# The DRAM-to-DRAM copy of the remaining residual rows into the output, on the sync engine's queue

A Trainium2 kernel in raw Bass, reviewed for correctness before it was run.

## The reference

~~~python
import numpy as np
import jax
import jax.numpy as jnp
def _softmax(x, axis=-1):
    return jax.nn.softmax(x, axis=axis)
def _gelu(x):
    return jax.nn.gelu(x, approximate=True)
def _silu(x):
    return jax.nn.silu(x)
def _sigmoid(x):
    return jax.nn.sigmoid(x)
def _layernorm(x, axis=-1, eps=1e-05):
    m = jnp.mean(x, axis=axis, keepdims=True)
    v = jnp.var(x, axis=axis, keepdims=True)
    return (x - m) / jnp.sqrt(v + eps)
def _scatter_add(tgt, idx, src, axis=0):
    return tgt.at[idx].add(src)
def _segment_sum(src, seg, n):
    return jax.ops.segment_sum(src, seg, n)
kernel_name = 'mk_adaln_ffn_d1_seqx_r4_611d1b'
def setup_inputs(seed: int=0):
    np.random.seed(seed)
    _w = jnp.asarray
    def _rec_inputs():
        import jax
        import jax.numpy as jnp
        _rk = jax.random.key(seed)
        x = -7.109e-05 + 0.9999 * jax.random.normal(jax.random.fold_in(_rk, 1), (64, 64, 1024), jnp.float32)
        _lenS = 64 - jax.random.randint(jax.random.fold_in(_rk, 7), (64,), 0, max(1, 64 // 4) + 1, jnp.int32)
        _lenS2 = 64 - jax.random.randint(jax.random.fold_in(_rk, 8), (64,), 0, max(1, 64 // 4) + 1, jnp.int32)
        itok_B_0_15 = jax.random.randint(jax.random.fold_in(_rk, 11), (64,), 0, 16, jnp.int32)
        return (x, itok_B_0_15)
    x, itok_B_0_15 = _rec_inputs()
    def _L0_cond_setup():
        import jax, jax.numpy as jnp
        import numpy as np
        NUM_CONDITIONS = 16
        IN_CH = 64
        OUT_CH = 64
        B = 64
        T = 1024
        key = jax.random.key(seed)
        k_x, k_w, k_c = jax.random.split(key, 3)
        x = jax.random.normal(k_x, (B, IN_CH, T), dtype=jnp.float32)
        bound = float(np.sqrt(6.0 / IN_CH))
        weights = jax.random.uniform(k_w, (NUM_CONDITIONS, IN_CH, OUT_CH), dtype=jnp.float32, minval=-bound, maxval=bound)
        condition = jax.random.randint(k_c, (B,), 0, NUM_CONDITIONS, dtype=jnp.int64)
        return {'x': x, 'weights': weights, 'condition': condition}
    _L0_cond_all = _L0_cond_setup()
    _L0_cond_in = {k: v for k, v in _L0_cond_all.items() if k in ('weights',)}
    del _L0_cond_all
    def _L0_ffn_setup():
        import jax, jax.numpy as jnp
        import numpy as np
        TOP_K = 2
        key = jax.random.key(seed)
        k0, k1, k2 = jax.random.split(key, 3)
        B, S, D, H, E = (4, 512, 1024, 1024, 8)
        sc = 1.0 / np.sqrt(D).astype(np.float32)
        x = jax.random.normal(k0, (B, S, D), dtype=jnp.float32)
        W_gate = jax.random.normal(k1, (D, E), dtype=jnp.float32) * sc
        b_gate = jnp.zeros((E,), dtype=jnp.float32)
        W_e = jax.random.normal(k2, (E, D, H), dtype=jnp.float32) * sc
        b_e = jnp.zeros((E, H), dtype=jnp.float32)
        return {'x': x, 'W_gate': W_gate, 'b_gate': b_gate, 'W_e': W_e, 'b_e': b_e}
    _L0_ffn_all = _L0_ffn_setup()
    _L0_ffn_in = {k: v for k, v in _L0_ffn_all.items() if k in ('W_gate', 'b_gate', 'W_e', 'b_e')}
    del _L0_ffn_all
    return {'x': x, 'itok_B_0_15': itok_B_0_15, 'L0_cond_weights': _L0_cond_in['weights'], 'L0_ffn_W_gate': _L0_ffn_in['W_gate'], 'L0_ffn_b_gate': _L0_ffn_in['b_gate'], 'L0_ffn_W_e': _L0_ffn_in['W_e'], 'L0_ffn_b_e': _L0_ffn_in['b_e']}
def reference(x, itok_B_0_15, L0_cond_weights, L0_ffn_W_gate, L0_ffn_b_gate, L0_ffn_W_e, L0_ffn_b_e):
    import jax
    import jax.numpy as jnp
    def _L0_cond_ref(x, weights, condition):
        import jax, jax.numpy as jnp
        import numpy as np
        NUM_CONDITIONS = 16
        IN_CH = 64
        OUT_CH = 64
        B = 64
        T = 1024
        W = weights[condition]
        return jnp.einsum('bct,bcd->bdt', x, W)
    def _L0_ffn_ref(x, W_gate, b_gate, W_e, b_e):
        import jax, jax.numpy as jnp
        import numpy as np
        TOP_K = 2
        logits = x @ W_gate + b_gate
        _, top_idx = jax.lax.top_k(logits, TOP_K)
        y_all = jax.nn.relu(jnp.einsum('bsd,edh->bseh', x, W_e) + b_e)
        y = jnp.take_along_axis(y_all, top_idx[..., None], axis=2)
        return y.mean(axis=2)
    x = x + _L0_ffn_ref(_L0_cond_ref(x, L0_cond_weights, itok_B_0_15), L0_ffn_W_gate, L0_ffn_b_gate, L0_ffn_W_e, L0_ffn_b_e)
    return x
_drawn_inputs = setup_inputs
def setup_inputs(seed=0):
    import zlib
    import numpy as np
    out = dict(_drawn_inputs(seed))
    spreads = {'L0_ffn_b_gate': (0.0, 0.1), 'L0_ffn_b_e': (0.0, 0.1)}
    factors = {}
    for name, (base, spread) in spreads.items():
        noise = np.random.default_rng([zlib.crc32(name.encode()), seed]).standard_normal(out[name].shape)
        drawn = base * np.exp(spread * noise) if base else spread * noise
        out[name] = jnp.asarray(drawn.astype(out[name].dtype))
    for name, factor in factors.items():
        out[name] = (out[name] * factor).astype(out[name].dtype)
    return out
~~~

## The kernel before

This version passed the check below.

~~~python
from contextlib import ExitStack
import numpy as np
import concourse.bass as bass
from concourse import mybir
from concourse.alu_op_type import AluOpType as ALU
P = 128
F32, F32R, BF16 = mybir.dt.float32, mybir.dt.float32r, mybir.dt.bfloat16
I32, U32 = mybir.dt.int32, mybir.dt.uint32
ACTF = mybir.ActivationFunctionType
AX = mybir.AxisListType
BANK = 512
class Chain:
    def __init__(self, eng, sem):
        self.eng, self.sem, self.base, self.n = eng, sem, 0, 0
    def turn(self, base):
        self.base, self.n = base, 0
    def __call__(self, ins):
        self.n += 1
        ins.then_inc(self.sem, 1)
        self.eng.wait_ge(self.sem, self.base + self.n)
def build(nc, x, itok, cond_w, gate_w, gate_b, exp_w, exp_b, out, y_dram, table):
    B, C, D = x.shape
    NCOND = cond_w.shape[0]
    E, _, H = exp_w.shape
    TOK = B * C
    PAIR = P // C
    KD = D // P
    NH = H // BANK
    NTILE = TOK // P
    G = 4
    NG = NTILE // G
    STORED = 2
    TPE = TOK // P
    NT = 2 * TOK // P + E - 1
    NL = NT + 2
    COLS = E * TPE
    ACOLS = COLS + TPE + E
    RAW = 4
    HALF = RAW * H
    SURE = 2 * TOK // P
    x_rows = x.rearrange("b c t -> (b c) t")
    w_rows = exp_w.rearrange("e (k p) h -> (e k p) h", p=P)
    with ExitStack() as both:
        def sb(ctx, name, shape, dt=F32):
            return ctx.enter_context(nc.sbuf_tensor(name, shape, dt))
        def pb(ctx, name, shape, dt=F32):
            return ctx.enter_context(nc.psum_tensor(name, shape, dt))
        def sem(name):
            return both.enter_context(nc.semaphore(name))
        w_hi = sb(both, "w_hi", [P, 4 * HALF], F32R)
        w_lo = sb(both, "w_lo", [P, 4 * HALF], F32R)
        raw = sb(both, "raw", [P, RAW, H])
        rows = sb(both, "rows", [P, G, D])
        idx_g = sb(both, "idx_g", [P, 2], U32)
        ident = sb(both, "ident", [P, P])
        idx_all = sb(both, "idx_all", [P, ACOLS], U32)
        tile_e = sb(both, "tile_e", [1, NL], I32)
        tile_s = sb(both, "tile_s", [1, NL], I32)
        tiles_n = sb(both, "tiles_n", [1, 1], I32)
        tile_c = sb(both, "tile_c", [1, NL], I32)
        s_raw = [sem(f"s_raw{i}") for i in range(RAW)]
        s_dve = sem("s_dve")
        s_hi = sem("s_hi")
        s_split = sem("s_split")
        s_yg = [sem(f"s_yg{i}") for i in range(2)]
        s_ixg = sem("s_ixg")
        s_copy = sem("s_copy")
        s_sp = sem("s_sp")
        s_step = sem("s_step")
        def load_chunk(sp, row, k):
            sp.dma_start(raw[:, k % RAW, :], w_rows[bass.ds(row, P), :]).then_inc(s_raw[k % RAW], 16)
        def split_hi(act, h):
            for k in range(RAW):
                at = (h % 4) * HALF + k * H
                act.wait_ge(s_raw[k], h * 16 + 16)
                nc.scalar.copy(w_hi[:, bass.ds(at, H)], raw[:, k, :]).then_inc(s_hi, 1)
        def split_lo(dve, h):
            for k in range(RAW):
                at = (h % 4) * HALF + k * H
                dve.wait_ge(s_raw[k], h * 16 + 16)
                dve.wait_ge(s_hi, h * RAW + (k + 1))
                nc.vector.tensor_tensor(w_lo[:, bass.ds(at, H)], raw[:, k, :], w_hi[:, bass.ds(at, H)],
                                        ALU.subtract).then_inc(s_split, 1)
        def gather(pool, t, slot):
            c = pool.value_load(tile_c[0:1, bass.ds(t, 1)], min_val=0, max_val=ACOLS - 1)
            nc.gpsimd.tensor_copy(idx_g[:, slot:slot + 1], idx_all[:, bass.ds(c, 1)]).then_inc(s_ixg, 1)
            pool.wait_ge(s_ixg, t + 1)
            pool.sem_inc(s_step, 1)
            pool.indirect_dma_start(
                out=rows[:, slot, :], out_offset=None, in_=y_dram,
                in_offset=bass.IndirectOffsetOnAxis(ap=idx_g[:, slot:slot + 1], axis=0)
            ).then_inc(s_yg[slot], 16)
        with ExitStack() as ph:
            xs = rows
            ys = sb(ph, "ys", [P, G, D])
            bd = sb(ph, "bd", [P, G, P])
            cw = sb(ph, "cw", [P, NCOND, C])
            cond = sb(ph, "cond", [1, B], I32)
            wg = sb(ph, "wg", [P, KD, E])
            wg2 = sb(ph, "wg2", [P, KD, 2 * E], F32R)
            stack = sb(ph, "stack", [2 * E, E])
            LT = sb(ph, "LT", [2 * E, G * P])
            gb = sb(ph, "gb", [P, E])
            zero = raw[:, 0, :]
            warm = sb(ph, "warm", [1, 2])
            spare = raw[:, 1, 0:COLS].bitcast(U32)
            before = sb(ph, "before", [P, P], BF16)
            ones = sb(ph, "ones", [P, P], BF16)
            ones_f = sb(ph, "ones_f", [P, P])
            rev_i = sb(ph, "rev_i", [P, E], I32)
            rev = sb(ph, "rev", [P, E])
            it_i = sb(ph, "it_i", [1, NL], I32)
            it_f = sb(ph, "it_f", [1, NL])
            toks = sb(ph, "toks", [P, 2, G], U32)
            L = sb(ph, "L", [P, G, E])
            L2 = sb(ph, "L2", [P, G, E])
            eq = sb(ph, "eq", [P, G, E])
            top = sb(ph, "top", [P, G])
            w12 = sb(ph, "w12", [P, 2, G])
            oh = sb(ph, "oh", [P, 2, G, E])
            mask = sb(ph, "mask", [P, G, E], BF16)
            seen = sb(ph, "seen", [P, G + 1, E], BF16)
            picked = sb(ph, "picked", [P, 2, G, E])
            rank_f = sb(ph, "rank_f", [P, 2, G])
            rank = sb(ph, "rank", [P, 2, G], I32)
            rank_tile = sb(ph, "rank_tile", [P, 2, G], I32)
            rank_row = sb(ph, "rank_row", [P, 2, G], I32)
            col = sb(ph, "col", [P, 2, G])
            adr = sb(ph, "adr", [P, 2, 2, G], U32)
            cnt_f = sb(ph, "cnt_f", [1, E])
            cnt_i = sb(ph, "cnt_i", [1, E], I32)
            ntile_i = sb(ph, "ntile_i", [1, E], I32)
            ntile = sb(ph, "ntile", [1, E])
            base = sb(ph, "base", [1, E + 1])
            jump = sb(ph, "jump", [1, E])
            lists = cw[0:1, :, :].rearrange("p n c -> p (n c)")
            ge, gej = (lists[:, i * NL * (E - 1):(i + 1) * NL * (E - 1)].rearrange("p (t e) -> p t e", e=E - 1)
                       for i in range(2))
            sums = sb(ph, "sums", [1, 2, NL])
            halves = sb(ph, "halves", [1, NL])
            psY = [pb(ph, f"psY{i}", [P, D]) for i in range(2)]
            psT = pb(ph, "psT", [P, KD, P])
            psG = pb(ph, "psG", [P, BANK])
            psR = pb(ph, "psR", [P, BANK])
            ranks_at, sums_at = slice(0, G * E), slice(2 * G * E, 3 * G * E)
            def turned(w, g, s=None):
                at = w[:, bass.ds((g % 2) * (G * D) + 2 * HALF, G * D)].rearrange("p (k c) -> p k c", k=KD)
                return at if s is None else at[:, :, s * P:(s + 1) * P]
            s_xin = [sem(f"s_xin{i}") for i in range(G)]
            s_xout = [sem(f"s_xout{i}") for i in range(G)]
            s_yout = [sem(f"s_yout{i}") for i in range(G)]
            s_cw = sem("s_cw")
            s_gw = sem("s_gw")
            s_spare = sem("s_spare")
            s_const = sem("s_const")
            s_clr = sem("s_clr")
            s_bd0 = sem("s_bd0")
            s_bd = sem("s_bd")
            s_y = sem("s_y")
            s_yc = sem("s_yc")
            s_t = sem("s_t")
            s_thi = sem("s_thi")
            s_tc = sem("s_tc")
            s_gw2 = sem("s_gw2")
            s_g = sem("s_g")
            s_LT = sem("s_LT")
            s_u = sem("s_u")
            s_L = sem("s_L")
            s_mask = sem("s_mask")
            s_rank = sem("s_rank")
            s_rr = sem("s_rr")
            s_adr = sem("s_adr")
            s_sc = [sem(f"s_sc{i}") for i in range(2)]
            s_scd = sem("s_scd")
            s_tok = sem("s_tok")
            s_cnt = sem("s_cnt")
            s_list = sem("s_list")
            s_tab = sem("s_tab")
            with nc.Block() as block:
                @block.sync
                def _(sp):
                    def load(row, s):
                        sp.dma_start(xs[:, s, :], x_rows[bass.ds(row, P), :]).then_inc(s_xin[s], 16)
                    sp.dma_start(cond[:, :], itok).then_inc(s_cw, 16)
                    for i in range(PAIR):
                        sp.dma_start(cw[C * i:C * (i + 1), :, :],
                                     cond_w.rearrange("n c d -> c n d")).then_inc(s_cw, 16)
                    for s in range(G):
                        load(s * P, s)
                        if s == 0:
                            sp.dma_start(wg[:, :, :], gate_w.rearrange("(k p) e -> p k e", p=P)).then_inc(s_gw, 16)
                            sp.dma_start(gb[:, :], gate_b.partition_broadcast(P)).then_inc(s_gw, 16)
                    def turn(g):
                        for s in range(G + 2):
                            if s < STORED:
                                sp.wait_ge(s_xin[s], g * 16 + 16)
                                sp.dma_start(out[bass.ds((g * G + s) * P, P), :], xs[:, s, :]).then_inc(s_xout[s], 16)
                            r = s - 2
                            if r >= 0:
                                sp.wait_ge(s_y, (g * G + r + 1) + G)
                                if r < STORED:
                                    sp.wait_ge(s_xout[r], g * 16 + 16)
                                sp.sem_inc(s_sp, 1)
                                load(((g + 1) * G + r) * P, r)
                    with sp.Fori(0, NG - 1, 1) as g:
                        turn(g)
                    for s in range(STORED):
                        sp.wait_ge(s_xin[s], NG * 16)
                        sp.dma_start(out[((NG - 1) * G + s) * P:((NG - 1) * G + s + 1) * P, :],
                                     xs[:, s, :]).then_inc(s_xout[s], 16)
                    sp.wait_ge(s_spare, 48)
                    for k in range(RAW):
                        load_chunk(sp, k * P, k)
                    with sp.Fori(0, NG, 1) as i:
                        at = i * (G * P) + STORED * P
                        rest = (G - STORED) * P
                        sp.dma_start(out[bass.ds(at, rest), :], x_rows[bass.ds(at, rest), :]).then_inc(s_copy, 16)
                        sp.wait_ge(s_copy, i * 16 + 16)
                        sp.sem_inc(s_sp, 1)
                    for k in range(RAW, KD):
                        sp.wait_ge(s_split, k - RAW + 1)
                        load_chunk(sp, k * P, k)
                    for s in range(STORED):
                        sp.wait_ge(s_xout[s], 16 * NG)
                @block.gpsimd
                def _(pool):
                    own = Chain(pool, s_clr)
                    own(nc.gpsimd.memset(ident[:, :], 0.0))
                    nc.gpsimd.memset(ones[:, :], 1.0)
                    own(nc.gpsimd.memset(ones_f[:, :], 1.0))
                    nc.gpsimd.affine_select(out=ident[:, :], in_=ident[:, :], compare_op=ALU.not_equal, fill=1.0,
                                            base=0, pattern=[[-1, P]], channel_multiplier=1)
                    own(nc.gpsimd.affine_select(out=before[:, :], in_=ones_f[:, :], compare_op=ALU.is_gt, fill=0.0,
                                                base=0, pattern=[[1, P]], channel_multiplier=-1))
                    nc.gpsimd.iota(rev_i[:, :], pattern=[[-1, E]], base=E, channel_multiplier=0)
                    own(nc.gpsimd.iota(it_i[:, :], pattern=[[1, NL]], base=0, channel_multiplier=0))
                    pool.sem_inc(s_const, 1)
                    nc.gpsimd.iota(toks[:, :, :], pattern=[[G * P, 2], [P, G]], base=0, channel_multiplier=1)
                    nc.gpsimd.iota(spare, pattern=[[0, COLS]], base=TOK, channel_multiplier=1)
                    nc.gpsimd.iota(idx_all[:, :], pattern=[[0, ACOLS]], base=TOK, channel_multiplier=1)
                    own(nc.gpsimd.memset(zero, 0.0))
                    pool.sem_inc(s_scd, 2)
                    pool.dma_start(table.rearrange("(p c) o -> p (c o)", p=P), spare).then_inc(s_spare, 16)
                    pool.dma_start(y_dram[TOK:TOK + P, :], zero).then_inc(s_spare, 16)
                    pool.dma_start(out[TOK:TOK + P, :], zero).then_inc(s_spare, 16)
                    pool.wait_ge(s_spare, 48)
                    LAND = 16 * 2 * G
                    def turn(g, p, pairs):
                        pool.wait_ge(s_adr, g + 1)
                        pool.sem_inc(s_step, 1)
                        for r in range(2):
                            for s in range(G):
                                pool.indirect_dma_start(
                                    out=table, out_offset=bass.IndirectOffsetOnAxis(ap=adr[:, p, r, s:s + 1], axis=0),
                                    in_=toks[:, p, s:s + 1], in_offset=None).then_inc(s_sc[p], 16)
                        if pairs is not None:
                            pool.wait_ge(s_sc[1 - p], pairs * LAND)
                            pool.sem_inc(s_scd, 1)
                            nc.gpsimd.tensor_scalar(toks[:, 1 - p, :], toks[:, 1 - p, :], 2 * G * P, None,
                                                    ALU.add).then_inc(s_tok, 1)
                            pool.wait_ge(s_tok, g)
                    turn(0, 0, None)
                    turn(1, 1, 1)
                    with pool.Fori(1, NG // 2, 1) as i:
                        turn(i * 2, 0, i)
                        turn(i * 2 + 1, 1, i + 1)
                    pool.wait_ge(s_sc[1], NG // 2 * LAND)
                    pool.dma_start(idx_all[:, 0:COLS], table.rearrange("(p c) o -> p (c o)", p=P)).then_inc(s_tab, 16)
                    pool.wait_ge(s_tab, 16)
                    pool.wait_ge(s_list, 1)
                    pool.wait_ge(s_y, NTILE + G)
                    for s in range(G):
                        if s < STORED:
                            pool.wait_ge(s_xout[s], 16 * NG)
                        pool.wait_ge(s_yout[s], 16 * NG)
                    for t in range(2):
                        gather(pool, t, t)
                @block.tensor
                def _(pe):
                    pe.sem_inc(s_y, G)
                    pe.sem_inc(s_g, 2)
                    def product(g, s):
                        n = g * G + s
                        pe.wait_ge(s_xin[s], g * 16 + 16)
                        pe.wait_ge(s_bd, (n + 1) * PAIR)
                        pe.wait_ge(s_yc, n + 1)
                        for h in range(D // BANK):
                            last = nc.tensor.matmul(psY[s % 2][:, h * BANK:(h + 1) * BANK], bd[:, s, :],
                                                    xs[:, s, h * BANK:(h + 1) * BANK], start=True, stop=True)
                        last.then_inc(s_y, 1)
                    def transposes(g, s):
                        n = g * G + s
                        pe.wait_ge(s_yc, n + 3)
                        for k in range(KD):
                            if k % (KD // 2) == 0:
                                pe.wait_ge(s_tc, n * 2 + (k // (KD // 2) + 1))
                            last = nc.tensor.transpose(psT[:, k, :], ys[:, s, k * P:(k + 1) * P], ident[:, :])
                            if k % (KD // 2) == KD // 2 - 1:
                                last.then_inc(s_t, 1)
                    def gate(g, part):
                        if part == 0:
                            pe.wait_ge(s_LT, g + 1)
                            pe.wait_ge(s_tc, (g * G + G + 1) * 2)
                        for k in range(part * (KD // 2), (part + 1) * (KD // 2)):
                            nc.tensor.matmul(psG[0:2 * E, :], wg2[:, k, :], turned(w_hi, g)[:, k, :],
                                             start=(k == 0), stop=False, skip_group_check=True)
                            last = nc.tensor.matmul(psG[0:E, :], wg2[:, k, 0:E], turned(w_lo, g)[:, k, :],
                                                    start=False, stop=(k == KD - 1), skip_group_check=True)
                        if part == 1:
                            last.then_inc(s_g, 1)
                    def unstack(g):
                        pe.wait_ge(s_LT, g + 2)
                        pe.wait_ge(s_rr, g + 1)
                        for s in range(G):
                            at = sums_at.start + s * E
                            last = nc.tensor.matmul(psR[:, at:at + E], LT[:, s * P:(s + 1) * P], stack[:, :],
                                                    start=True, stop=True)
                        last.then_inc(s_u, 1)
                    def ranks(g):
                        pe.wait_ge(s_mask, g + 1)
                        nc.tensor.matmul(psR[:, ranks_at], before[:, :], mask[:, :, :].rearrange("p g e -> p (g e)"),
                                         start=True, stop=False)
                        nc.tensor.matmul(psR[:, ranks_at], ones[:, :],
                                         seen[:, 0:G, :].rearrange("p g e -> p (g e)"),
                                         start=False, stop=True).then_inc(s_rank, 1)
                    def turn(g, first=False, second=False, last=False):
                        for s in range(G):
                            if not (last and s >= G - 2):
                                product(g + (s + 2) // G, (s + 2) % G)
                            if not (last and s == G - 1):
                                transposes(g + (s + 1) // G, (s + 1) % G)
                            if s in (0, 1) and not first:
                                gate(g - 1, s)
                            if s == 0 and not (first or second):
                                ranks(g - 2)
                            if s == 2 and not first:
                                unstack(g - 1)
                    product(0, 0)
                    product(0, 1)
                    pe.wait_ge(s_const, 1)
                    transposes(0, 0)
                    pe.wait_ge(s_gw2, 1)
                    turn(0, first=True)
                    turn(1, second=True)
                    with pe.Fori(2, NG - 1, 1) as g:
                        turn(g)
                    turn(NG - 1, last=True)
                    gate(NG - 1, 0)
                    gate(NG - 1, 1)
                    ranks(NG - 2)
                    unstack(NG - 1)
                    ranks(NG - 1)
                    nc.tensor.matmul(psG[:, 0:E], ones[:, :], seen[:, G, :], start=True, stop=True).then_inc(s_cnt, 1)
                @block.scalar
                def _(act):
                    act.sem_inc(s_yc, 2)
                    act.sem_inc(s_LT, 1)
                    act.wait_ge(s_bd0, 1)
                    nc.scalar.activation(warm[:, :], warm[:, :], ACTF.Relu)
                    act.wait_ge(s_cw, 16 * (PAIR + 1))
                    act.wait_ge(s_bd0, 2)
                    regs = [act.alloc_register(f"cond{i}") for i in range(G * PAIR)]
                    def conditions(g):
                        act.load(regs, cond[0:1, bass.ds(g * (G * PAIR), G * PAIR)])
                    def diagonal(s):
                        for i in range(PAIR):
                            c = act.snap(regs[s * PAIR + i], min_val=0, max_val=NCOND - 1)
                            rows = slice(C * i, C * (i + 1))
                            nc.scalar.copy(bd[rows, s, C * i:C * (i + 1)],
                                           cw[rows, bass.ds(c, 1), :].rearrange("p o c -> p (o c)")).then_inc(s_bd, 1)
                    def high(g, s):
                        n = g * G + s
                        act.wait_ge(s_g, g + 1)
                        for b in range(2):
                            act.wait_ge(s_t, n * 2 + (b + 1))
                            ks = slice(b * (KD // 2), (b + 1) * (KD // 2))
                            nc.scalar.copy(turned(w_hi, g, s)[:, ks, :], psT[:, ks, :]).then_inc(s_thi, 1)
                    def logits_out(g):
                        act.wait_ge(s_g, g + 3)
                        nc.scalar.copy(LT[:, :], psG[0:2 * E, :]).then_inc(s_LT, 1)
                    def turn(g, first=False, last=False):
                        if not last:
                            conditions(g + 1)
                        for s in range(G):
                            n = g * G + s
                            act.wait_ge(s_y, n + 1 + G)
                            if not first:
                                act.wait_ge(s_yout[s], g * 16)
                            nc.scalar.copy(ys[:, s, :], psY[s % 2][:, :]).then_inc(s_yc, 1)
                            if not (first and s == 0):
                                high(g - (s == 0), (s - 1) % G)
                            act.wait_ge(s_yc, n + 3)
                            act.dma_start(y_dram[bass.ds(n * P, P), :], ys[:, s, :]).then_inc(s_yout[s], 16)
                            if s == G - 1 and not first:
                                logits_out(g - 1)
                            if not last:
                                diagonal(s)
                    conditions(0)
                    for s in range(G):
                        diagonal(s)
                    turn(0, first=True)
                    with act.Fori(1, NG - 1, 1) as g:
                        turn(g)
                    turn(NG - 1, last=True)
                    high(NG - 1, G - 1)
                    logits_out(NG - 1)
                    for h in range(2):
                        split_hi(act, h)
                    for s in range(G):
                        act.wait_ge(s_yout[s], 16 * NG)
                @block.vector
                def _(dve):
                    own = Chain(dve, s_dve)
                    V = nc.vector
                    V.memset(warm[:, :], 0.0).then_inc(s_bd0, 1)
                    V.memset(bd[:, :, :], 0.0).then_inc(s_bd0, 1)
                    dve.sem_inc(s_tc, 2)
                    dve.sem_inc(s_rr, 1)
                    own(V.memset(seen[:, :, :], 0.0))
                    dve.wait_ge(s_const, 1)
                    V.tensor_copy(it_f[:, :], it_i[:, :])
                    own(V.tensor_copy(rev[:, :], rev_i[:, :]))
                    dve.wait_ge(s_gw, 32)
                    GE = [P, G, E]
                    revb = rev[:, :].unsqueeze(1).to_broadcast(GE)
                    own(V.tensor_copy(wg2[:, :, 0:E], wg[:, :, :]))
                    own(V.tensor_tensor(wg2[:, :, E:2 * E], wg[:, :, :], wg2[:, :, 0:E], ALU.subtract))
                    own(V.tensor_tensor(stack[:, :], ident[0:2 * E, 0:E], ident[0:2 * E, E:2 * E], ALU.add))
                    dve.sem_inc(s_gw2, 1)
                    def low(g, s):
                        n = g * G + s
                        dve.wait_ge(s_g, g + 1)
                        for b in range(2):
                            ks = slice(b * (KD // 2), (b + 1) * (KD // 2))
                            dve.wait_ge(s_thi, n * 2 + (b + 1))
                            V.tensor_tensor(turned(w_lo, g, s)[:, ks, :], psT[:, ks, :],
                                            turned(w_hi, g, s)[:, ks, :], ALU.subtract).then_inc(s_tc, 1)
                    def logits(g):
                        dve.wait_ge(s_u, g + 1)
                        V.tensor_tensor(L[:, :, :], psR[:, sums_at].rearrange("p (g e) -> p g e", e=E),
                                        gb[:, :].unsqueeze(1).to_broadcast(GE), ALU.add).then_inc(s_L, 1)
                    def choose(g, r):
                        if r == 0:
                            dve.wait_ge(s_L, g + 1)
                        src = (L, L2)[r]
                        own(V.tensor_reduce(top[:, :], src[:, :, :], AX.X, ALU.max))
                        own(V.tensor_tensor(eq[:, :, :], src[:, :, :],
                                            top[:, :].unsqueeze(2).to_broadcast(GE), ALU.is_ge))
                        own(V.tensor_tensor(eq[:, :, :], eq[:, :, :], revb, ALU.mult))
                        own(V.tensor_reduce(w12[:, r, :], eq[:, :, :], AX.X, ALU.max))
                        own(V.tensor_tensor(oh[:, r, :, :], w12[:, r, :].unsqueeze(2).to_broadcast(GE), revb,
                                            ALU.is_equal))
                        if r == 0:
                            own(V.scalar_tensor_tensor(L2[:, :, :], oh[:, 0, :, :], -3.0e38, L[:, :, :],
                                                       ALU.mult, ALU.add))
                    def masks():
                        own(V.tensor_tensor(mask[:, :, :], oh[:, 0, :, :], oh[:, 1, :, :], ALU.add))
                        own(V.tensor_copy(seen[:, 0, :], seen[:, G, :]))
                        for s in range(G):
                            own(V.tensor_tensor(seen[:, s + 1, :], seen[:, s, :], mask[:, s, :], ALU.add))
                        dve.sem_inc(s_mask, 1)
                    def slots(g):
                        dve.wait_ge(s_rank, g + 1)
                        own(V.tensor_tensor(picked[:, :, :, :], oh[:, :, :, :],
                                            psR[:, ranks_at].rearrange("p (g e) -> p g e", e=E).unsqueeze(1)
                                            .to_broadcast([P, 2, G, E]), ALU.mult))
                        dve.sem_inc(s_rr, 1)
                        own(V.tensor_reduce(rank_f[:, :, :], picked[:, :, :, :], AX.X, ALU.add))
                        own(V.tensor_copy(rank[:, :, :], rank_f[:, :, :]))
                        V.tensor_scalar(rank_tile[:, :, :], rank[:, :, :], 7, None, ALU.logical_shift_right)
                        V.tensor_scalar(rank_row[:, :, :], rank[:, :, :], P - 1, None, ALU.bitwise_and)
                        own(V.tensor_scalar(col[:, :, :], w12[:, :, :], -TPE, E * TPE, ALU.mult, ALU.add))
                        own(V.tensor_tensor(col[:, :, :], col[:, :, :], rank_tile[:, :, :], ALU.add))
                        dve.wait_ge(s_scd, g + 1)
                        own(V.scalar_tensor_tensor(adr[:, bass.ds(g % 2, 1), :, :].rearrange("p o r s -> p (o r) s"),
                                                   rank_row[:, :, :], COLS, col[:, :, :],
                                                   ALU.mult, ALU.add))
                        dve.sem_inc(s_adr, 1)
                    def turn(g, second=False, last=False):
                        low(g, 1)
                        if not second:
                            slots(g - 2)
                        low(g, 2)
                        low(g, 3)
                        logits(g - 1)
                        choose(g - 1, 0)
                        if not last:
                            low(g + 1, 0)
                        choose(g - 1, 1)
                        masks()
                        if last:
                            slots(g - 1)
                    for s in range(G + 1):
                        low(s // G, s % G)
                    turn(1, second=True)
                    start = own.n
                    STEPS = 11 + 2 + G + 6
                    with dve.Fori(2, NG - 1, 1) as g:
                        own.turn((g - 2) * STEPS + start)
                        turn(g)
                        assert own.n == STEPS, own.n
                    own.turn((NG - 3) * STEPS + start)
                    turn(NG - 1, last=True)
                    logits(NG - 1)
                    choose(NG - 1, 0)
                    choose(NG - 1, 1)
                    masks()
                    slots(NG - 1)
                    dve.wait_ge(s_cnt, 1)
                    own(V.tensor_scalar(cnt_f[:, :], psG[0:1, 0:E], P - 1, None, ALU.add))
                    own(V.tensor_copy(cnt_i[:, :], cnt_f[:, :]))
                    own(V.tensor_scalar(ntile_i[:, :], cnt_i[:, :], 7, None, ALU.logical_shift_right))
                    V.tensor_copy(ntile[:, :], ntile_i[:, :])
                    own(V.memset(base[:, :], 0.0))
                    for e in range(1, E + 1):
                        own(V.tensor_tensor(base[:, e:e + 1], base[:, e - 1:e], ntile[:, e - 1:e], ALU.add))
                    V.tensor_copy(tiles_n[:, :], base[:, E:E + 1])
                    own(V.tensor_scalar(jump[:, :], ntile[:, :], -1.0, TPE, ALU.mult, ALU.add))
                    SH = [1, NL, E - 1]
                    own(V.tensor_tensor(ge[:, :, :], it_f[:, :].unsqueeze(2).to_broadcast(SH),
                                        base[:, 1:E].unsqueeze(1).to_broadcast(SH), ALU.is_ge))
                    own(V.tensor_tensor(gej[:, :, :], ge[:, :, :], jump[:, 0:E - 1].unsqueeze(1).to_broadcast(SH),
                                        ALU.mult))
                    own(V.tensor_reduce(sums[:, 0, :], ge[:, :, :], AX.X, ALU.add))
                    own(V.tensor_reduce(sums[:, 1, :], gej[:, :, :], AX.X, ALU.add))
                    V.tensor_copy(tile_e[:, :], sums[:, 0, :])
                    V.tensor_tensor(tile_c[:, :], sums[:, 1, :], it_f[:, :], ALU.add)
                    own(V.tensor_scalar(halves[:, :], sums[:, 0, :], 2.0, E, ALU.add, ALU.min))
                    own(V.tensor_scalar(tile_s[:, :], halves[:, :], 2.0, None, ALU.mult))
                    dve.sem_inc(s_list, 1)
                    for h in range(2):
                        split_lo(dve, h)
        with ExitStack() as ph:
            bias = sb(ph, "bias", [P, 2 * H])
            yg = rows[:, 0:2, :]
            a_hi = sb(ph, "a_hi", [P, 2, D], F32R)
            a_lo = sb(ph, "a_lo", [P, 2, D], F32R)
            o_sb = rows[:, 2:4, :]
            idx_s = sb(ph, "idx_s", [P, 2], U32)
            psT = [pb(ph, f"psT2{i}", [P, D]) for i in range(2)]
            psO = [pb(ph, f"psO{i}", [P, H]) for i in range(2)]
            s_bias = sem("s_bias")
            s_ixs = sem("s_ixs")
            s_tr = sem("s_tr")
            s_ahi = sem("s_ahi")
            s_alo = sem("s_alo")
            s_mm = sem("s_mm")
            s_bo = sem("s_bo")
            s_out = sem("s_out")
            s_add = sem("s_add")
            def always(t, do):
                do()
            def guard(eng):
                n = eng.value_load(tiles_n[0:1, 0:1], min_val=SURE, max_val=NT)
                def there(t, do):
                    with eng.If(n > t):
                        do()
                return there
            with nc.Block() as block:
                @block.sync
                def _(sp):
                    def load_bias(e):
                        sp.wait_ge(s_split, e * KD + 1)
                        sp.sem_inc(s_sp, 1)
                        sp.dma_start(bias[:, bass.ds((e % 2) * H, H)],
                                     exp_b[bass.ds(e, 1), :].rearrange("o h -> (o h)").partition_broadcast(P)
                                     ).then_inc(s_bias, 16)
                    load_bias(0)
                    for s in range(2):
                        sp.wait_ge(s_yg[s], 16)
                    with sp.Fori(1, E, 1) as e:
                        for k in range(KD):
                            sp.wait_ge(s_split, e * KD + (k - RAW + 1))
                            sp.sem_inc(s_sp, 1)
                            load_chunk(sp, e * D + k * P, k)
                        load_bias(e)
                    sp.wait_ge(s_bias, 16 * E)
                @block.gpsimd
                def _(pool):
                    def regather(t, slot):
                        pool.wait_ge(s_tr, t - 1)
                        gather(pool, t, slot)
                    def scatter(t, slot, first=False):
                        if not first:
                            pool.wait_ge(s_add, t * 16)
                        c = pool.value_load(tile_c[0:1, bass.ds(t, 1)], min_val=0, max_val=ACOLS - 1)
                        nc.gpsimd.tensor_copy(idx_s[:, slot:slot + 1], idx_all[:, bass.ds(c, 1)]).then_inc(s_ixs, 1)
                        pool.wait_ge(s_ixs, t + 1)
                        pool.wait_ge(s_out, t + 1)
                        pool.sem_inc(s_step, 1)
                        pool.indirect_dma_start(
                            out=out, out_offset=bass.IndirectOffsetOnAxis(ap=idx_s[:, slot:slot + 1], axis=0),
                            in_=o_sb[:, slot, :], in_offset=None, compute_op=ALU.add).then_inc(s_add, 16)
                    regather(2, 0)
                    scatter(0, 0, first=True)
                    with pool.Fori(0, (SURE - 4) // 2, 1) as i:
                        for j in range(2):
                            t = i * 2 + (j + 1)
                            regather(t + 2, (j + 1) % 2)
                            scatter(t, (j + 1) % 2)
                    there = guard(pool)
                    FROM = SURE - 3
                    with pool.Fori(0, (NT - FROM) // 2, 1) as i:
                        for j in range(2):
                            t = i * 2 + (FROM + j)
                            there(t + 2, lambda: regather(t + 2, (FROM + j) % 2))
                            there(t, lambda: scatter(t, (FROM + j) % 2))
                    pool.wait_ge(s_add, pool.value_load(tiles_n[0:1, 0:1], min_val=SURE, max_val=NT) * 16)
                def split_to(eng, reg, target, body):
                    with eng.While(lambda: eng.snap(reg) < target):
                        body(eng, eng.snap(reg))
                        eng.reg_add(reg, reg, 1)
                def tiles(eng, name, parts, finish, body):
                    reg = eng.alloc_register(name)
                    eng.reg_mov(reg, 2)
                    def needed(v):
                        e = eng.value_load(tile_e[0:1, bass.ds(v, 1)], min_val=0, max_val=E - 1)
                        split_to(eng, reg, eng.snap(e * 2 + 2), body)
                    def ahead(v):
                        t = eng.value_load(tile_s[0:1, bass.ds(v, 1)], min_val=0, max_val=2 * E)
                        with eng.If(eng.snap(reg) < t):
                            body(eng, eng.snap(reg))
                            eng.reg_add(reg, reg, 1)
                    parts(0, 0)
                    ahead(0)
                    def step(v, s, run, first=False):
                        run(v, lambda: parts(v, s))
                        run(v - 1, lambda: (needed(v - 1), finish(v - 1, (s + 1) % 2, first)))
                        run(v, lambda: ahead(v))
                    step(1, 1, always, first=True)
                    step(2, 0, always, first=True)
                    with eng.Fori(0, (SURE - 4) // 2, 1) as i:
                        for j in range(2):
                            step(i * 2 + (3 + j), (1 + j) % 2, always)
                    there = guard(eng)
                    FROM = SURE - 1
                    with eng.Fori(0, (NT - FROM) // 2, 1) as i:
                        for j in range(2):
                            step(i * 2 + (FROM + j), (FROM + j) % 2, there)
                    there(NT - 1, lambda: (needed(NT - 1), finish(NT - 1, (NT - 1) % 2, False)))
                    split_to(eng, reg, 2 * E, body)
                @block.tensor
                def _(pe):
                    pe.sem_inc(s_mm, 2)
                    def transposes(t, s):
                        pe.wait_ge(s_yg[s], (t // 2) * 16 + 16)
                        pe.wait_ge(s_alo, t + 1)
                        for k in range(KD):
                            last = nc.tensor.transpose(psT[s][:, k * P:(k + 1) * P], yg[:, s, k * P:(k + 1) * P],
                                                       ident[:, :])
                        last.then_inc(s_tr, 1)
                    def products(t, s):
                        e = pe.value_load(tile_e[0:1, bass.ds(t, 1)], min_val=0, max_val=E - 1)
                        slot = pe.snap((e % 2) * (2 * HALF))
                        pe.wait_ge(s_alo, t + 3)
                        pe.wait_ge(s_split, (e + 1) * KD)
                        pe.wait_ge(s_bo, t + 1)
                        for k in range(KD):
                            for a, ws in ((a_hi, (w_hi, w_lo)), (a_lo, (w_hi,))):
                                for w in ws:
                                    for h in range(NH):
                                        last = nc.tensor.matmul(
                                            psO[s][:, h * BANK:(h + 1) * BANK], a[:, s, k * P:(k + 1) * P],
                                            w[:, bass.ds(slot + (k * H + h * BANK), BANK)],
                                            start=(k == 0 and a is a_hi and w is w_hi),
                                            stop=(k == KD - 1 and a is a_lo))
                        last.then_inc(s_mm, 1)
                    def step(t, s, run):
                        run(t + 1, lambda: transposes(t + 1, (s + 1) % 2))
                        run(t, lambda: products(t, s))
                    transposes(0, 0)
                    with pe.Fori(0, (SURE - 2) // 2, 1) as i:
                        for j in range(2):
                            step(i * 2 + j, j, always)
                    there = guard(pe)
                    FROM = SURE - 2
                    with pe.Fori(0, (NT - 1 - FROM) // 2, 1) as i:
                        for j in range(2):
                            step(i * 2 + (FROM + j), (FROM + j) % 2, there)
                    there(NT - 1, lambda: products(NT - 1, (NT - 1) % 2))
                @block.scalar
                def _(act):
                    def parts(t, s):
                        act.wait_ge(s_tr, t + 1)
                        act.wait_ge(s_mm, t + 1)
                        nc.scalar.copy(a_hi[:, s, :], psT[s][:, :]).then_inc(s_ahi, 1)
                    def finish(t, s, first):
                        act.wait_ge(s_bo, t + 3)
                        nc.scalar.activation(o_sb[:, s, :], o_sb[:, s, :], ACTF.Relu, scale=0.5).then_inc(s_out, 1)
                    tiles(act, "split_a", parts, finish, split_hi)
                @block.vector
                def _(dve):
                    dve.sem_inc(s_alo, 2)
                    dve.sem_inc(s_bo, 2)
                    def parts(t, s):
                        dve.wait_ge(s_ahi, t + 1)
                        dve.wait_ge(s_mm, t + 1)
                        nc.vector.tensor_tensor(a_lo[:, s, :], psT[s][:, :], a_hi[:, s, :],
                                                ALU.subtract).then_inc(s_alo, 1)
                    def finish(t, s, first):
                        e = dve.value_load(tile_e[0:1, bass.ds(t, 1)], min_val=0, max_val=E - 1)
                        dve.wait_ge(s_bias, e * 16 + 16)
                        dve.wait_ge(s_mm, t + 3)
                        if not first:
                            dve.wait_ge(s_add, (t - 1) * 16)
                        nc.vector.tensor_tensor(o_sb[:, s, :], psO[s][:, :], bias[:, bass.ds((e % 2) * H, H)],
                                                ALU.add).then_inc(s_bo, 1)
                    tiles(dve, "split_v", parts, finish, split_lo)
_INS = ["x", "itok_B_0_15", "L0_cond_weights", "L0_ffn_W_gate", "L0_ffn_b_gate", "L0_ffn_W_e", "L0_ffn_b_e"]
def kernel(**inputs):
    import numpy as _np
    import concourse.bacc as _bacc
    from concourse import mybir as _mybir
    from concourse.bass_utils import run_bass_kernel_spmd as _run
    nc = _bacc.Bacc("TRN2", target_bir_lowering=False, num_devices=1)
    arrays, aps = {}, []
    for name in _INS:
        a = _np.ascontiguousarray(inputs[name])
        if name == "itok_B_0_15":
            a = a.reshape(1, -1)
        arrays[f"in_{name}"] = a
        aps.append(nc.dram_tensor(f"in_{name}", a.shape, _mybir.dt.from_np(a.dtype), kind="ExternalInput").ap())
    batches, channels, features = arrays["in_x"].shape
    experts = arrays["in_L0_ffn_W_e"].shape[0]
    tokens = batches * channels
    out = nc.dram_tensor("out", (tokens + P, features), F32, kind="ExternalOutput").ap()
    y_dram = nc.dram_tensor("y_rows", (tokens + P, features), F32).ap()
    table = nc.dram_tensor("slot_table", (experts * tokens, 1), U32).ap()
    build(nc, *aps, out, y_dram, table)
    r = _run(nc, [arrays], core_ids=[0])
    return r.results[0]["out"][:tokens].reshape(batches, channels, features)
~~~

## The change

The rows of `x` that the sync engine does not store from SBUF are copied straight from `x` to `out`, 256 rows for each of eight groups. The earlier loop waited for each copy to land before it issued the next, so every copy paid its full completion latency. The new code issues group 0 ahead of the loop. Each trip then issues the next copy before it waits for the previous one, so two copies overlap, and a last wait covers all eight before the phase goes on.

~~~diff
--- before.py
+++ after.py
@@ -210,14 +210,18 @@
                                      xs[:, s, :]).then_inc(s_xout[s], 16)
                     sp.wait_ge(s_spare, 48)
                     for k in range(RAW):
                         load_chunk(sp, k * P, k)
-                    with sp.Fori(0, NG, 1) as i:
-                        at = i * (G * P) + STORED * P
+                    def copy_rest(i):
                         rest = (G - STORED) * P
-                        sp.dma_start(out[bass.ds(at, rest), :], x_rows[bass.ds(at, rest), :]).then_inc(s_copy, 16)
-                        sp.wait_ge(s_copy, i * 16 + 16)
+                        at = bass.ds(i * (G * P) + STORED * P, rest)
+                        sp.dma_start(out[at, :], x_rows[at, :]).then_inc(s_copy, 16)
+                    copy_rest(0)
+                    with sp.Fori(1, NG, 1) as i:
+                        copy_rest(i)
+                        sp.wait_ge(s_copy, i * 16)
                         sp.sem_inc(s_sp, 1)
+                    sp.wait_ge(s_copy, NG * 16)
                     for k in range(RAW, KD):
                         sp.wait_ge(s_split, k - RAW + 1)
                         load_chunk(sp, k * P, k)
                     for s in range(STORED):
~~~

## The check

The check is the build for the chip, then a run in the instruction-level simulator with its race detector on. The run must end, and the outputs must be finite and agree with the reference within bounds. The ways it can end:

A. it passes
B. a data race: two accesses to the same memory (SBUF, PSUM or DRAM) that nothing orders, a PSUM bank conflict among them
C. a semaphore race: a wait that different increments can meet, or an increment or clear that is not ordered with a wait and can change what the wait sees
D. deadlock or hang: instructions wait on each other for ever, whether the build finds the cycle, the simulator stops, or the run times out
E. NaN or inf turns up in an output or on the way
F. wrong values: finite, but they differ from the reference by more than the check allows
G. a read of memory that was never written or still holds another tile's data, or an access out of bounds
H. the build refuses the kernel: no space, an operand or instruction that the hardware rules do not allow, or a check of the builder such as low-precision accumulation
I. the chip stops the program with an error

## The review, before the run

**Sizes.** `TOK` = 64·64 = 4096, so `NTILE` = 32 and `NG` = 8. `rest` = (4−2)·128 = 256 rows, which is 1 MiB per copy. The call `copy_rest(0)` and the trips i = 1..7 cover rows i·512+256 to i·512+511 for i = 0..7. No group is missed or copied twice, and the last row is 4095, inside both tensors.

**Rows of `out`.** The direct stores write the first 256 rows of each group, and Pool writes zeros to `out[TOK:TOK + P, :]`. The copies touch neither range, and no two copies overlap. The accumulating scatters in the second phase read and write all of `out`. They start after the first block, and SP now leaves its copy code only after `sp.wait_ge(s_copy, NG * 16)`. Eight copies of 16 make exactly 128, so that wait needs every increment and the data is safe. No data race is found here.

**Hang.** In trip i, copies 0..i have been issued, worth (i+1)·16, and the wait asks for i·16. It can always be met. The last wait asks for exactly the total. `s_sp` is only incremented in the code shown and no wait uses it, so one trip fewer (7 instead of 8) changes nothing.

**Chunk loads.** `load_chunk(sp, k * P, k)` for k = 0..3 is still issued before the copies. Chunks 4..7 still follow all copies and keep their `s_split` waits, so `raw` slots are reused as before. `s_raw` is untouched.

**Build, numerics, uninitialised reads.** The slice `at` is the same expression as before, given a plain integer once. Dtypes and shapes of the DMA are unchanged. `x_rows` is an input, and no arithmetic changed.

**`s_copy`, the place that deserves the least trust.** Before, one copy was in flight at a time: `wait_ge(s_copy, i * 16 + 16)` followed each issue, so each threshold was the sum of everything issued. Now trip 1 issues copy 1 while copy 0 is outstanding and waits for 16. Both copies add up to 16 to the same counter, so 32 is possible when 16 is asked for.

A DMA's 16 is the sum of single increments from up to sixteen engines that finish independently. The Trainium skill's page on DMA bandwidth and descriptors says that two DMAs in flight on one semaphore can satisfy a wait meant for the first. Early engines of the second fill the count. For example, 12 from copy 0 and 4 from copy 1 meet the wait for 16 while part of copy 0 is missing. The shared SP queue does not cure this, since that page denies FIFO completion per issuing engine. Trips 2 to 7 have the same shape, with one extra copy outstanding at each wait.

The consequence for values is nil: the intermediate wait only paces the loop, and the last wait is exact. The wait is nevertheless one that different increments can meet, which a race detector can report whatever the data does.

**Evidence in the surrounding code.** Most DMA semaphores here are one per slot (`s_xin[s]`, `s_xout[s]`, `s_yout[s]`, `s_raw[k]`, `s_yg[slot]`, `s_sc[p]`), or are waited on at the full total (`s_cw`, `s_gw`, `s_spare`). That keeps every threshold unambiguous.

The counter-example is `s_bias`. `load_bias(1)` follows `s_split >= 12`, which Vector reaches before `finish(0)` waits for 16, so no semaphore orders the second bias load after that wait. That passed, so the detector may order one queue's DMAs, or may look only at what is in flight. In time, bias 0 should land long before bias 1 is issued. The two 1 MiB copies are outstanding together on every trip, so the precedent is weak comfort.

Two semaphores by parity of i, or no intermediate wait at all, would remove the doubt.

Chances: A 38%, B 2%, C 56%, D 1%, E 0.5%, F 0.5%, G 0.5%, H 1%, I 0.5%.

Forecast: C.

## The result

The version failed with a semaphore race.

~~~text
SemaphoreRace: SP (I-175) waits for semaphore $110 s_copy >= 16, which can be met by SP (I-157) (incremented it to 16) and also by SP (I-171) (incremented it to 32): on hardware the wait may pass after either.
~~~

## The repair

A later version passed the same check. Against the failing version:

~~~diff
--- before.py
+++ after.py
@@ -64,7 +64,7 @@
         s_split = sem("s_split")
         s_yg = [sem(f"s_yg{i}") for i in range(2)]
         s_ixg = sem("s_ixg")
-        s_copy = sem("s_copy")
+        s_copy = [sem(f"s_copy{i}") for i in range(2)]
         s_sp = sem("s_sp")
         s_step = sem("s_step")
         def load_chunk(sp, row, k):
@@ -211,16 +211,19 @@
                     sp.wait_ge(s_spare, 48)
                     for k in range(RAW):
                         load_chunk(sp, k * P, k)
-                    def copy_rest(i):
+                    def copy_rest(i, j):
                         rest = (G - STORED) * P
                         at = bass.ds(i * (G * P) + STORED * P, rest)
-                        sp.dma_start(out[at, :], x_rows[at, :]).then_inc(s_copy, 16)
-                    copy_rest(0)
-                    with sp.Fori(1, NG, 1) as i:
-                        copy_rest(i)
-                        sp.wait_ge(s_copy, i * 16)
-                        sp.sem_inc(s_sp, 1)
-                    sp.wait_ge(s_copy, NG * 16)
+                        sp.dma_start(out[at, :], x_rows[at, :]).then_inc(s_copy[j], 16)
+                    copy_rest(0, 0)
+                    copy_rest(1, 1)
+                    with sp.Fori(1, NG // 2, 1) as i:
+                        for j in range(2):
+                            sp.wait_ge(s_copy[j], i * 16)
+                            sp.sem_inc(s_sp, 1)
+                            copy_rest(i * 2 + j, j)
+                    for j in range(2):
+                        sp.wait_ge(s_copy[j], NG // 2 * 16)
                     for k in range(RAW, KD):
                         sp.wait_ge(s_split, k - RAW + 1)
                         load_chunk(sp, k * P, k)
~~~

## Why

**The lines.** The fault is that one semaphore, `s_copy`, counts two copies that are in flight together, while a wait asks for less than the two add up to. `copy_rest(0)` issues copy 0 before the loop. Each trip then runs `copy_rest(i)` first and `sp.wait_ge(s_copy, i * 16)` after it.

**The arithmetic.** In trip i = 1 copy 0 has been issued and nothing has waited for it. `copy_rest(1)` issues copy 1, so the increments under way add up to 32. The wait then asks for 1·16 = 16. The tool names exactly this: a wait on `s_copy >= 16` that one instruction meets by incrementing to 16 and another by incrementing to 32.

By those values I-157 is copy 0 and I-171 is the copy of the loop body in its first trip. The message prints no source lines, so this match comes from counting.

In the passing version the wait was `sp.wait_ge(s_copy, i * 16 + 16)` directly after each issue. Its threshold was the sum of everything issued so far, so only the last of those increments could meet it. The change bought its overlap by lowering the threshold below that sum.

Trips 2 to 7 have the same shape, with (i+1)·16 issued against i·16 asked for. The tool printed one case only. The last wait, `sp.wait_ge(s_copy, NG * 16)`, asks for all 128 and has no such ambiguity.

**The repair.** Two things in it work together.

- `s_copy = [sem(f"s_copy{i}") for i in range(2)]` and `.then_inc(s_copy[j], 16)` give each of the two copies in flight its own counter.
- In the loop, `sp.wait_ge(s_copy[j], i * 16)` now stands before `copy_rest(i * 2 + j, j)`. At that point exactly i copies have been issued on `s_copy[j]`, worth i·16. The threshold is the full sum again, and the next increment on that semaphore does not exist until the wait has passed.

Splitting the semaphore while still issuing on `s_copy[j]` before waiting for the earlier copies on that same `s_copy[j]` would leave the ambiguity (not run). Moving the wait first while keeping one semaphore and one copy ahead of the loop would remove it, but would put the copies back in series (not run).

The overlap survives: `copy_rest(0, 0)` and `copy_rest(1, 1)` start two copies, and the trips i = 1..3 issue copies 2 to 7. The closing waits ask for `NG // 2 * 16` = 64 on each semaphore, the sum of four copies, so the guarantee that all eight have landed is kept.

This cures the ambiguity: each wait now stands for a definite copy. It does not correct any value, since no value depended on the middle wait.

**Lines without a part in it.** The computation of `rest` and `at` is unchanged. `sp.sem_inc(s_sp, 1)` runs six times in the copy loop instead of seven, and no wait shown uses `s_sp`.

**Not settled.** The earlier version passed with `s_bias`, where a second load can also be issued before Vector waits for 16. Nothing shown tells why the detector accepted that. Dropping the middle wait and keeping only the last one would also leave no partial threshold; that was not run.

## On a chip

The wait could really pass early on a chip: the Trainium skill's page on DMA bandwidth and descriptors says that early engine completions of a later DMA can fill the count meant for an earlier one. In this kernel the code shows no harm to the data, because after the middle wait come only `sp.sem_inc(s_sp, 1)` and further copies to other rows, and the exact wait for 128 closes the copy code. The likely effect is looser pacing, with more than two copies outstanding; no chip run is shown.

## The review in hindsight

The review forecast the right letter. The step that decided it was the count in trip 1: "Both copies add up to 16 to the same counter, so 32 is possible when 16 is asked for." The tool's message has the same two numbers. It also separated the two questions well, finding the values safe by the last wait while holding that the middle wait was still ambiguous.

It kept 38% for a pass. The one counter-example it named was `s_bias`, and it offered two reasons why that precedent had passed: the detector "may order one queue's DMAs, or may look only at what is in flight". The run shows that sharing SP's queue did not excuse the copies, so the first reason would not have saved this code. Whether the second explains `s_bias` remains open.

One of its two proposed cures, "Two semaphores by parity of i", is what the repair uses. It did not say where the wait must then stand relative to the next issue on the same semaphore, and that placement matters.

## What to carry to other kernels

When a loop of DMAs is changed from "issue, wait" to "issue the next, then wait for the previous", add up for each wait all increments that can have been issued on its semaphore by then. Where a wait asks for less than that sum, one cure is to give each transfer in flight its own semaphore, and to wait for that semaphore's full sum before issuing on it again. A final wait for the exact total protects what is ordered after it, but does not make the partial waits before it sound.
